# A change to a kernel

A Trainium2 kernel in Tile for eight cores. Each change is traced through the code before it is run; then its result is given, and at the end why.

## The inputs

From the reference program:

~~~python
kernel_name = 'mk_seq_postln_d1_jaxref_r8_88bb48'
~~~

The reference program's inputs, by name, type and shape, before any split over the cores:

~~~text
L0_attn_X: bfloat16 [8, 256, 256]
L0_attn_ln_g: bfloat16 [256]
L0_attn_ln_b: bfloat16 [256]
L0_attn_Wq: bfloat16 [256, 256]
L0_attn_bq: bfloat16 [256]
L0_attn_Wk: bfloat16 [256, 256]
L0_attn_bk: bfloat16 [256]
L0_attn_Wv: bfloat16 [256, 256]
L0_attn_bv: bfloat16 [256]
L0_attn_Wo: bfloat16 [256, 256]
L0_attn_bo: bfloat16 [256]
L0_ffn_gate_w: bfloat16 [64, 256]
L0_ffn_gate_up_proj: bfloat16 [64, 256, 192]
L0_ffn_down_proj: bfloat16 [64, 96, 256]
L0_ffn_shared_gate_w: bfloat16 [192, 256]
L0_ffn_shared_up_w: bfloat16 [192, 256]
L0_ffn_shared_down_w: bfloat16 [256, 192]
~~~

## The kernel

This version passes the check below.

~~~python
import numpy as np
import ml_dtypes
import concourse.bass as bass
from concourse import mybir
BF = mybir.dt.bfloat16
F32 = mybir.dt.float32
F16 = mybir.dt.float16
F32R = mybir.dt.float32r
ALU = mybir.AluOpType
ACTF = mybir.ActivationFunctionType
AX = mybir.AxisListType
CORES = ("core_a", "core_b", "hbm")
EPS = 1e-5
E, CAP, I = 64, 64, 96
EG = 8
def input_shard_spec():
    return {"L0_attn_X": (CORES, None, None), "L0_ffn_gate_up_proj": (CORES, None, None), "L0_ffn_down_proj": (CORES, None, None)}
def _consts():
    a = np.zeros((128, 520), np.float32)
    p = np.arange(128)[:, None]
    f = np.arange(128)[None, :]
    a[:, 0:128] = p == f
    a[:, 128:256] = 1.0
    a[:, 256:384] = np.where(f > p, -1e30, 0.0)
    a[:, 384:512] = np.where(f < p, -1e30, 0.0)
    q = np.arange(128)
    a[:, 512] = (q // 16) % 2 == 0
    a[:, 513] = (q // 16) % 2 == 1
    a[:, 514:516] = 0.25 * a[:, 512:514]
    a[:, 516] = q % 32 == 16
    a[:, 517] = q % 32 == 0
    c = np.zeros((128, 800), np.float32)
    c[:, 0:512] = np.tile(np.repeat(np.arange(64) + 1, 2), 4)[None, :]
    c[:, 512:640] = p < f
    c[:, 640:768] = (p % 8 == f % 8) & (p // 8 < f // 8)
    c[:, 768] = np.arange(128) // 2 + 1
    c[:, 769] = np.arange(128) % 2 == 0
    c[:, 770] = np.arange(128) % 2 == 1
    s = np.zeros((128, 2, 4, 64, 2), np.float32)
    for row in range(128):
        kind, el = (row % 32) // 16, row % 16
        s[row, el // 8, el % 8 // 2, :, el % 2] = -1.0 if kind else 2.0 * (np.arange(64) - 31)
    w = np.zeros((128, 15, 128), np.float32)
    w[:, 7] = p < f
    w[:, 8:] = 1.0
    return tuple(v.astype(ml_dtypes.bfloat16) for v in (a, c, s.reshape(128, 1024), w.reshape(128, 1920)))
def kernel(tc, ins, outs):
    nc = tc.nc
    out = outs[0]
    sp, act, dve, pool, pe = nc.sync, nc.scalar, nc.vector, nc.gpsimd, nc.tensor
    ca, cc_, cs_, cw_ = _consts()
    cadram = nc.inline_tensor(ca, name="kca")
    ccdram = nc.inline_tensor(cc_, name="kcc")
    csdram = nc.inline_tensor(cs_, name="kcs")
    cwdram = nc.inline_tensor(cw_, name="kcw")
    from contextlib import ExitStack
    with ExitStack() as st:
        sb = st.enter_context(tc.sbuf_pool(name="sb", bufs=1))
        pst = ExitStack()
        ps = pst.enter_context(tc.psum_pool(name="ps", bufs=1))
        st.enter_context(tc.manual_schedule())
        def T(shape, dt, name, **kw):
            return sb.tile(shape, dt, name=name, **kw)
        def PA(k, name):
            return ps.tile([128, 1024], F32, name=name, tag=f"A{k}")
        def PB(k, name):
            return ps.tile([128, 2, 512], F32, name=name, tag=f"B{k}")
        x = T([128, 2, 256], BF, "x")
        sp.dma_start(out=x[:], in_=ins["L0_attn_X"][0].rearrange("(i p) d -> p i d", p=128))
        ca_ = T([128, 520], BF, "ca")
        act.dma_start(out=ca_[:], in_=cadram[:, :])
        ident, ones, maskneg, maskT = (ca_[:, i * 128:(i + 1) * 128] for i in range(4))
        rows = T([1, 6, 256], BF, "rows")
        W = {n: T([128, 2, 256], F32R, n) for n in ("Wq", "Wk", "Wv", "Wo")}
        def ldrow(q, i, n):
            q.dma_start(out=rows[:, i, :], in_=ins["L0_attn_" + n][:].unsqueeze(0))
        def ldw(n):
            pool.dma_start(out=W[n][:], in_=ins["L0_attn_" + n][:, :].rearrange("(k p) d -> p k d", p=128))
        ldrow(act, 4, "bq")
        ldrow(act, 5, "bk")
        ldrow(sp, 0, "ln_g")
        ldrow(sp, 1, "ln_b")
        warm = T([128, 256], BF, "warm")
        dve.memset(warm[:], 1.0)
        pid = dve.partition_id()
        eps_w = T([1, 1], F32, "eps_w")
        dve.memset(eps_w[:], 0.0)
        act.activation(out=eps_w[:], in_=eps_w[:], func=ACTF.Exp)
        ldrow(sp, 2, "bv")
        ldrow(sp, 3, "bo")
        gw = T([64, 256], BF, "gw")
        sp.dma_start(out=gw[:], in_=ins["L0_ffn_gate_w"][:, :])
        cst = T([128, 800], BF, "cst")
        sp.dma_start(out=cst[:], in_=ccdram[:, :])
        iota, U, Lmat = cst[:, 0:512], cst[:, 512:640], cst[:, 640:768]
        sg = T([96, 2, 256], BF, "sg")
        sp.dma_start(out=sg[:], in_=ins["L0_ffn_shared_gate_w"][:, :].rearrange("(k p) d -> p k d", p=96))
        su = T([96, 2, 256], BF, "su")
        sp.dma_start(out=su[:], in_=ins["L0_ffn_shared_up_w"][:, :].rearrange("(k p) d -> p k d", p=96))
        sd = T([128, 2, 192], BF, "sd")
        sp.dma_start(out=sd[:], in_=ins["L0_ffn_shared_down_w"][:, :].rearrange("(k p) d -> p k d", p=128))
        bob = T([128, 256], BF, "bob")
        sp.dma_start(out=bob[:], in_=ins["L0_attn_bo"][:].unsqueeze(0).to_broadcast([128, 256]))
        xb = T([128, 2, 256], F32R, "xb")
        wgu = T([128, 2 * EG * 192 + 32], BF, "wgu")
        for k in range(2):
            sp.dma_start(out=wgu[:, k * EG * 192:(k + 1) * EG * 192].rearrange("p (e f) -> p e f", e=EG),
                         in_=ins["L0_ffn_gate_up_proj"][:, k * 128:(k + 1) * 128, :].rearrange("e p f -> p e f"))
        wdn = T([96, EG, 256], BF, "wdn")
        sp.dma_start(out=wdn[:], in_=ins["L0_ffn_down_proj"][:, :, :].rearrange("e p f -> p e f"))
        ahead = T([128, 8, 128], BF, "ahead")
        pid_sp = sp.partition_id()
        sp.dma_start(out=ahead[:].rearrange("p t f -> p (t f)"), in_=cwdram[:, bass.ds(pid_sp * 128, 1024)])
        xall = T([128, 8, 2, 256], BF, "xall")
        mfull = T([128, 8, 128], BF, "mfull")
        mwall = T([128, 8, 16], BF, "mwall")
        wwall = T([128, 8, 18], BF, "wwall")
        shall = T([96, 8, 512], BF, "shall")
        eall = [T([128, 8, 256], BF, f"eall{q}") for q in range(4)]
        p8all = T([128, 8, 256], BF, "p8all")
        fin = [T([128, 8, 256], BF, f"fin{i}") for i in range(2)]
        pw = T([1, 1], F32, "pw")
        pool.memset(pw[:], 1.0)
        mhalf = T([128, 2], F32, "mhalf")
        pool.memset(mhalf[:], -0.5)
        ldw("Wq")
        ldw("Wk")
        ldw("Wv")
        cc = st.enter_context(tc.collective(replica_groups=[list(range(8))], shared_outs=[xall[:], mfull[:], mwall[:], wwall[:], shall[:], p8all[:], *(t[:] for t in eall), fin[0][:], fin[1][:]], sems=13))
        sem_x0, sem_x1, sem_c, sem_m, sem_w, sem_s, sem_p, *sem_ef = cc.sems
        sem_e, sem_f = sem_ef[:4], sem_ef[4:]
        def warmup(tile, n):
            for _ in range(n):
                pe.matmul(tile, lhsT=warm[:, 0:128], rhs=warm[:], start=True, stop=True)
        def rstd(mv, rs):
            pool.tensor_scalar(out=mv[:, 1::2], in0=mv[:, 1::2], scalar1=EPS, scalar2=None, op0=ALU.add)
            pool.tensor_tensor(out=rs, in0=mv[:, 1::2], in1=mhalf[:, 0:rs.shape[-1]], op=ALU.pow)
        zt = []
        for k in range(2):
            zt.append(PA(k, f"zt{k}"))
        wu = PB(0, "wu")
        warmup(wu[:, 0, 0:256], 16)
        mv1 = T([128, 2, 2], F32, "mv1")
        rs1 = T([128, 2], F32, "rs1")
        z = [T([128, 256], F32R, f"z{i}") for i in range(2)]
        s6 = T([128, 2, 6], F32, "s6")
        for i in range(2):
            dve.bn_stats(out=s6[:, i], in_=x[:, i, :])
            dve.bn_aggr(out=mv1[:, i], in_=s6[:, i])
        rstd(mv1[:].rearrange("p i t -> p (i t)"), rs1[:])
        idf = T([128, 128], F32R, "idf")
        act.copy(out=idf[:], in_=ident)
        pcb = PB(1, "pc")
        pc = pcb[:, 0, :]
        cols = T([128, 12], F32, "cols")
        kcol = T([128, 6], F32, "kcol")
        dve.tensor_copy(out=kcol[:], in_=ca_[:, 512:518])
        def rowcols(c, i):
            for k in range(2):
                pe.matmul(pc[:, c + k:c + k + 1], lhsT=rows[:, i, k * 128:(k + 1) * 128], rhs=ones[0:1, 0:1], start=True, stop=True)
        rowcols(0, 0)
        rowcols(2, 1)
        warmup(wu[:, 0, 0:256], 4)
        dve.tensor_scalar(out=z[0][:], in0=x[:, 0, :], scalar1=mv1[:, 0, 0:1], scalar2=rs1[:, 0:1], op0=ALU.subtract, op1=ALU.mult)
        dve.tensor_scalar(out=z[1][:], in0=x[:, 1, :], scalar1=mv1[:, 1, 0:1], scalar2=rs1[:, 1:2], op0=ALU.subtract, op1=ALU.mult)
        dve.tensor_copy(out=cols[:, 0:4], in_=pc[:, 0:4])
        xT = T([128, 2, 256], F32R, "xT")
        for i in range(2):
            for k in range(2):
                pe.transpose(zt[k][:, i * 128:(i + 1) * 128].bitcast(F32R), z[i][:, k * 128:(k + 1) * 128], idf[:])
        rowcols(4, 4)
        rowcols(6, 5)
        warmup(wu[:, 0, 0:256], 4)
        act.activation(out=xT[:, 0, :], in_=zt[0][:, 0:256], func=ACTF.Identity, scale=cols[:, 0:1], bias=cols[:, 2:3])
        dve.tensor_scalar(out=xT[:, 1, :], in0=zt[1][:, 0:256], scalar1=cols[:, 1:2], scalar2=cols[:, 3:4], op0=ALU.mult, op1=ALU.add)
        xT0 = T([128, 2, 256], BF, "xT0")
        xps = zt[0][:, 512:768].bitcast(BF).rearrange("p (k t) -> p k t", k=2)
        for k in range(2):
            for i in range(2):
                pe.transpose(xps[:, k, i * 128:(i + 1) * 128], x[:, i, k * 128:(k + 1) * 128], ident)
        act.copy(out=xT0[:], in_=xps)
        biq = T([128, 2], F32, "biq")
        bik = T([128, 2, 2], F32, "bik")
        dve.tensor_scalar(out=biq[:], in0=pc[:, 4:6], scalar1=0.25, scalar2=None, op0=ALU.mult)
        for r in range(2):
            dve.tensor_scalar(out=bik[:, r], in0=pc[:, 6:8], scalar1=kcol[:, r:r + 1], scalar2=None, op0=ALU.mult)
        ldw("Wo")
        csel = T([128, 2, 4, 128], F32R, "csel")
        nmp = [T([128, 2, 128], BF, f"nmp{u}") for u in range(8)]
        for u in range(8):
            pool.memset(nmp[u][:], 0.0)
        QT = T([128, 2, 256], F32R, "QT")
        KT = [T([128, 256], F32R, f"KT{g}") for g in range(4)]
        P = [T([128, 4, 384], F16, f"P{g}") for g in range(4)]
        ntS = [T([128, 2, 128], BF, f"ntS{u}") for u in range(8)]
        va = T([128, 2, 16, 17], F16, "va")
        pool.memset(va[:, :, :, 16:17], 1.0)
        nA = iter(range(100))
        def nxtA(name):
            return PA(next(nA) % 2, name)
        def proj(G):
            pq, pk = PB(0, "pq"), PB(1, "pk")
            for t, n_ in ((pq, "Wq"), (pk, "Wk")):
                for k in range(2):
                    pe.matmul(t[:, 0, 0:256], lhsT=W[n_][:, k, 128 * G:128 * G + 128], rhs=xT[:, k, :], start=(k == 0), stop=(k == 1))
            return pq.rearrange("p a b -> p (a b)"), pk.rearrange("p a b -> p (a b)")
        def evq(pq, G):
            act.activation(out=QT[:, G, :], in_=pq[:, 0:256], func=ACTF.Identity, scale=0.25, bias=biq[:, G:G + 1])
        def evk(pk, G):
            for r in range(2):
                if G == 0:
                    dve.tensor_scalar(out=KT[2 * G + r][:], in0=pk[:, 0:256], scalar1=kcol[:, r:r + 1], scalar2=bik[:, r, G:G + 1], op0=ALU.mult, op1=ALU.add)
                else:
                    act.activation(out=KT[2 * G + r][:], in_=pk[:, 0:256], func=ACTF.Identity, scale=kcol[:, r:r + 1], bias=bik[:, r, G:G + 1])
        def diag(s):
            return s.rearrange("p (a b) -> p a b", b=128)[:, 0::2, :]
        def masks(s, m, stop, fill=0):
            for n in range(fill or 2):
                jj = n % 2
                pe.matmul(diag(s[:, jj * 512:jj * 512 + 384]), lhsT=ident, rhs=m.unsqueeze(1).to_broadcast([128, 2, 128]), start=fill > 0, stop=stop)
        def rows_of(u, jj):
            return slice(64 * (u % 2) + 32 * jj, 64 * (u % 2) + 32 * jj + 32)
        def p1mm(s, u, c):
            g = u // 2
            for jj in range(2):
                r = rows_of(u, jj)
                cs = slice(jj * 512 + 128 * c, jj * 512 + 128 + 256 * c)
                pe.matmul(s[:, cs], lhsT=QT[r, g // 2, c * 128:(c + 1) * 128], rhs=KT[g][r, 0:128 + 128 * c], start=(c == 0), stop=False)
        def p2mm(s, u, c):
            g = u // 2
            for jj in range(2):
                r = rows_of(u, jj)
                cs = slice(jj * 512 + 256 * c, jj * 512 + 256 + 128 * c)
                pe.matmul(s[:, cs], lhsT=KT[g][r, c * 128:(c + 1) * 128], rhs=QT[r, g // 2, 128 * c:256], start=(c == 0), stop=False)
        def heads2(s, lo, hi_):
            return s[:, 0:768].rearrange("p (a b) -> p a b", b=128)[:, lo // 128::4, :] if hi_ - lo == 128 else s[:, 128:896].rearrange("p (a b) -> p a b", b=256)[:, 0::2, :]
        def rowmax(s, u):
            nv = nmp[u][:].rearrange("p i (j c) -> p i j c", j=4)
            j = 2 * (u % 2)
            for i, (lo, hi_) in enumerate(((0, 128), (128, 384))):
                dve.tensor_reduce(out=nv[:, i, j:j + 2, 0:1], in_=heads2(s, lo, hi_), axis=AX.X, op=ALU.max, negate=True)
        sa, sb_ = {}, {}
        WoT = T([128, 2, 256], F32R, "WoT")
        xbT = T([128, 2, 256], F32R, "xbT")
        sdT = T([96, 2, 256], BF, "sdT")
        WG = T([128, 2, 64], F32R, "WG")
        def spare(s):
            return s.rearrange("p (a b) -> p a b", b=512)[:, :, 384:512]
        def side_in(h):
            for a in range(2):
                pe.transpose(spare(sa[h])[:, a].bitcast(F32R), W["Wo"][:, a, (h - 5) * 128:(h - 4) * 128], idf[:])
        def side_out(h):
            dve.tensor_copy(out=WoT[:, h - 5, :].rearrange("p (k d) -> p k d", k=2), in_=spare(sa[h]))
        def passes(first, second, fill=0):
            for u in second:
                sb_[u] = nxtA("s2") if u == 6 else PB(1 - u // 7 if u > 4 else u % 2, "s2").rearrange("p a b -> p (a b)")
            for u in first:
                sa[u] = nxtA("s1")
                if fill:
                    masks(sa[u], maskneg, True, fill)
                if u in (5, 6):
                    side_in(u)
            for c in range(2):
                for u in first:
                    p1mm(sa[u], u, c)
                for u in second:
                    p2mm(sb_[u], u, c)
            for u in second:
                submax(u)
            for u in first:
                masks(sa[u], maskneg, True)
            for u in second:
                masks(sb_[u], maskT, True)
            for u in first:
                rowmax(sa[u], u)
                if u in (5, 6):
                    side_out(u)
        def addmax(u, spare):
            nt = spare[:, 896:1024].bitcast(BF).rearrange("p (i q) -> p i q", i=2)
            for i in range(2):
                pe.transpose(nt[:, i, :], nmp[u][:, i, :], ident)
            r = slice(64 * (u % 2), 64 * (u % 2) + 64)
            act.copy(out=ntS[u][r], in_=nt[r])
        def submax(u):
            ss = sb_[u]
            for c in range(2):
                for jj in range(2):
                    r = rows_of(u, jj)
                    cs = slice(jj * 512 + 256 * c, jj * 512 + 256 + 128 * c)
                    pe.matmul(ss[:, cs], lhsT=ca_[r, 517:518].to_broadcast([32, 128]),
                              rhs=ntS[u][r].rearrange("p i q -> p (i q)")[:, 128 * c:256], start=False, stop=False)
        def expo(u):
            j = 2 * (u % 2)
            act.activation(out=P[u // 2][:, j:j + 2, :], in_=sb_[u].rearrange("p (a b) -> p a b", a=2)[:, :, 0:384], func=ACTF.Exp)
        def vproj():
            pv = PA(1, "pv")
            for i in range(2):
                pvi = pv[:, i * 512:i * 512 + 256]
                for k in range(2):
                    pe.matmul(pvi, lhsT=xT[:, k, i * 128:(i + 1) * 128], rhs=W["Wv"][:, k, :], start=(k == 0), stop=False)
                pe.matmul(pvi, lhsT=ones[0:1, :], rhs=rows[:, 2, :], start=False, stop=True)
            act.copy(out=va[:, :, :, 0:16], in_=pv.rearrange("p (i f) -> p i f", i=2)[:, :, 0:256].rearrange("p i (h d) -> p i h d", d=16))
        def attv(pa, g, i):
            for j in range(4):
                h = 8 * (g // 2) + 2 * j + g % 2
                src = ((0, 0),) if i == 0 else ((1, 0), (2, 1))
                o_ = pa[:, i * 512 + h * 17:i * 512 + h * 17 + 17]
                for n, (c, kt) in enumerate(src):
                    pe.matmul(o_, lhsT=P[g][:, j, c * 128:(c + 1) * 128], rhs=va[:, kt, h, :], start=(n == 0), stop=(n == len(src) - 1))
        pq, pk = proj(0)
        evq(pq, 0)
        evk(pk, 0)
        gst = T([64, 6], F32, "gst")
        gmv = T([64, 2], F32, "gmv")
        gwc = T([64, 256], F32R, "gwc")
        gT = T([128, 2, 64], F32R, "gT")
        dve.bn_stats(out=gst[:], in_=gw[:])
        dve.bn_aggr(out=gmv[:], in_=gst[:])
        dve.tensor_scalar(out=gwc[:], in0=gw[:], scalar1=gmv[:, 0:1], scalar2=None, op0=ALU.subtract)
        vproj()
        passes([0], [])
        passes([1], [])
        pq, pk = proj(1)
        passes([2], [])
        evq(pq, 1)
        evk(pk, 1)
        addmax(0, pq)
        for k in range(2):
            pe.transpose(pk[:, 512 + k * 64:512 + (k + 1) * 64].bitcast(F32R), gwc[:, k * 128:(k + 1) * 128], idf[0:64, 0:64])
        bocol = T([128, 2], F32, "bocol")
        for k in range(2):
            pe.matmul(pq[:, 768 + k:769 + k], lhsT=rows[:, 3, k * 128:(k + 1) * 128], rhs=ones[0:1, 0:1], start=True, stop=True)
        act.copy(out=bocol[:], in_=pq[:, 768:770])
        act.copy(out=gT[:].rearrange("p k e -> p (k e)"), in_=pk[:, 512:640])
        addmax(1, pk)
        parity = T([128, 2], F32, "parity")
        pool.tensor_copy(out=parity[:], in_=cst[:, 769:771])
        slotid = T([128, 1], F32, "slotid")
        pool.tensor_scalar(out=slotid[:], in0=cst[:, 768:769], scalar1=-32.0, scalar2=None, op0=ALU.add)
        sqb = T([128, 1], F32, "sqb")
        pool.tensor_scalar(out=sqb[:], in0=slotid[:], scalar1=slotid[:], scalar2=-1.0, op0=ALU.mult, op1=ALU.mult)
        pool.tensor_scalar(out=sqb[:], in0=sqb[:], scalar1=1.0, scalar2=None, op0=ALU.add)
        hz = T([96, 8, 64, 2], BF, "hz")
        pool.memset(hz[:], 0.0)
        pool.memset(wgu[:, 2 * EG * 192:], 0.0)
        for i in range(2):
            pool.tensor_tensor(out=xb[:, i, :], in0=x[:, i, :], in1=bob[:], op=ALU.add)
        for k in range(2):
            pool.tensor_scalar(out=xbT[:, k, :], in0=xT0[:, k, :], scalar1=bocol[:, k:k + 1], scalar2=None, op0=ALU.add)
        pool.dma_start(out=csel[:].rearrange("p a b c -> p (a b c)"), in_=csdram[:, :])
        for h in range(3, 8):
            passes([h], [h - 3])
            addmax(h - 1, sb_[h - 3])
            expo(h - 3)
        def attn_v(g):
            for i in range(2):
                attv(pat, g, i)
        passes([], [5])
        expo(5)
        passes([], [6])
        addmax(7, sb_[6])
        wgp = sb_[6][:, 384:512]
        for k in range(2):
            for m in range(2):
                pe.matmul(wgp[:, k * 64:(k + 1) * 64], lhsT=WoT[:, m, k * 128:(k + 1) * 128], rhs=gT[:, m, :], start=(m == 0), stop=(m == 1))
        dve.tensor_copy(out=WG[:].rearrange("p k e -> p (k e)"), in_=wgp)
        expo(6)
        pat = nxtA("pa")
        attn_v(0)
        attn_v(1)
        passes([], [7])
        expo(7)
        attn_v(2)
        wu = PB(1, "wu")
        warmup(wu[:, 0, 0:256], 6)
        attn_v(3)
        av = [T([128, 16, 16], F32R, f"av{i}") for i in range(2)]
        rc = T([128, 2, 16], F32, "rc")
        paa = pat.rearrange("p (i f) -> p i f", i=2)[:, :, 0:272].rearrange("p i (h c) -> p i h c", c=17)
        dve.reciprocal(out=rc[:].unsqueeze(3), in_=paa[:, :, :, 16:17])
        for i in range(2):
            dve.tensor_tensor(out=av[i][:], in0=paa[:, i, :, 0:16], in1=rc[:, i].unsqueeze(2).to_broadcast([128, 16, 16]), op=ALU.mult)
        pst.close()
        ps = st.enter_context(tc.psum_pool(name="ps2", bufs=1, reuse_waits="tile"))
        def P1(tag, name):
            return ps.tile([128, 512], F32, name=name, tag=f"t{tag}")
        tiles = [P1(k, f"first{k}") for k in range(8)]
        aT = [T([128, 2, 128], F32R, f"aT{i}") for i in range(2)]
        ys = [T([128, 256], F32, f"ys{i}") for i in range(2)]
        hi = [T([128, 256], BF, f"hi{i}") for i in range(2)]
        mv2 = [T([128, 2], F32, f"mv2{i}") for i in range(2)]
        rs2 = [T([128, 1], F32, f"rs2{i}") for i in range(2)]
        s62 = T([128, 2, 6], F32, "s62")
        sgT = T([128, 2, 192], BF, "sgT")
        suT = T([128, 2, 192], BF, "suT")
        mx = T([128, 2, 8], F32, "mx")
        nmx = T([128, 2], F32, "nmx")
        msk = T([128, 8, 2, 8], BF, "msk")
        ex = T([128, 2, 64], F32, "ex")
        sm = T([128, 2], F32, "sm")
        mwx = T([128, 8, 18], BF, "mwx")
        pool.memset(mwx[:, :, 16:18], 0.0)
        po, at, lg = tiles[0:2], tiles[4:6], [t[:, 0:64] for t in tiles[6:8]]
        wtb = tiles[2][:].bitcast(BF)
        flat = "p k t -> p (k t)"
        for i in range(2):
            pe.matmul(po[i][:, 0:256], lhsT=idf[:], rhs=xb[:, i, :], start=True, stop=False)
        for i in range(2):
            for k in range(2):
                pe.matmul(lg[i], lhsT=xbT[:, k, i * 128:(i + 1) * 128], rhs=gT[:, k, :], start=(k == 0), stop=False)
        for i in range(2):
            for k in range(2):
                pe.transpose(at[i][:, k * 128:(k + 1) * 128].bitcast(F32R), av[i][:].rearrange("p h d -> p (h d)")[:, k * 128:(k + 1) * 128], idf[:])
        def fill(n):
            warmup(tiles[3][:, 256:512], n)
        fill(3)
        act.copy(out=aT[0][:].rearrange(flat), in_=at[0][:, 0:256])
        dve.tensor_copy(out=aT[1][:].rearrange(flat), in_=at[1][:, 0:256])
        for i in range(2):
            for k in range(2):
                pe.matmul(po[i][:, 0:256], lhsT=aT[i][:, k, :], rhs=W["Wo"][:, k, :], start=False, stop=(k == 1))
            for k in range(2):
                pe.matmul(lg[i], lhsT=aT[i][:, k, :], rhs=WG[:, k, :], start=False, stop=(k == 1))
        for src, off in ((sg, 0), (su, 384)):
            for k in range(2):
                for m in range(2):
                    c = off + k * 192 + m * 96
                    pe.transpose(wtb[:, c:c + 96], src[:, m, k * 128:(k + 1) * 128], ident[0:96, 0:96])
        ce = "p (c e) -> p c e"
        def choose(i):
            dve.tensor_tensor(out=msk[:, :, i, :], in0=lg[i].rearrange(ce, e=8), in1=mx[:, i, 5:6].unsqueeze(2).to_broadcast([128, 8, 8]), op=ALU.is_ge)
        def stats(i):
            dve.bn_aggr(out=mv2[i][:], in_=s62[:, i])
            rstd(mv2[i], rs2[i][:])
        dve.bn_stats(out=s62[:, 0], in_=po[0][:, 0:256])
        dve.max(out=mx[:, 0, :], in_=lg[0])
        stats(0)
        choose(0)
        dve.max(out=mx[:, 1, :], in_=lg[1])
        dve.bn_stats(out=s62[:, 1], in_=po[1][:, 0:256])
        choose(1)
        stats(1)
        for i in range(2):
            act.copy(out=ys[i][:], in_=po[i][:, 0:256])
        act.copy(out=sgT[:].rearrange("p k m -> p (k m)"), in_=wtb[:, 0:384])
        act.copy(out=suT[:].rearrange("p k m -> p (k m)"), in_=wtb[:, 384:768])
        inc_m = cc.remote_dma_broadcast_einops(mwall[:], msk[:].rearrange("p c i e -> p c (i e)"), remote_sem=sem_m, rearrange="R p S f -> S p R f")
        inc_x = [None, None]
        def normed(i):
            dve.tensor_scalar(out=hi[i][:], in0=ys[i][:], scalar1=mv2[i][:, 0:1], scalar2=rs2[i][:], op0=ALU.subtract, op1=ALU.mult)
            inc_x[i] = cc.remote_dma_broadcast_einops(xall[:, :, i, :], hi[i][:], remote_sem=(sem_x0, sem_x1)[i], repeat="R p f -> S p R f")
        normed(0)
        sdps = tiles[6][:, 256:512].bitcast(BF).rearrange("p (a d) -> p a d", a=2)
        for a in range(2):
            for k in range(2):
                pe.transpose(sdps[0:96, a, k * 128:(k + 1) * 128], sd[:, k, a * 96:(a + 1) * 96], ident)
        fill(1)
        fill(4)
        normed(1)
        hT = T([128, 2, 256], BF, "hT")
        mskm = T([128, 2, 64], BF, "mskm")
        hAB = T([128, 2, 256], BF, "hAB")
        shAB = T([96, 2, 256], BF, "shAB")
        def turn(i):
            hTp = P1(4 + i, f"hTp{i}")[:].bitcast(BF)
            for k in range(2):
                pe.transpose(hTp[:, k * 128:(k + 1) * 128], hi[i][:, k * 128:(k + 1) * 128], ident)
            act.copy(out=hT[:, :, i * 128:(i + 1) * 128], in_=hTp[:, 0:256].rearrange("p (k t) -> p k t", k=2))
        def shared(i):
            for dst, wT in ((gu0, sgT), (gu1, suT)):
                for m in range(2):
                    for k in range(2):
                        c = i * 256 + m * 128
                        pe.matmul(dst[:, c:c + 128], lhsT=wT[:, k, m * 96:(m + 1) * 96], rhs=hT[:, k, i * 128:(i + 1) * 128], start=(k == 0), stop=(k == 1))
        turn(0)
        fill(2)
        def weights():
            dve.reciprocal(out=sm[:], in_=sm[:])
            dve.tensor_tensor(out=mwx[:, :, 0:16].rearrange("p c (i e) -> p i c e", e=8), in0=ex[:].rearrange("p i (c e) -> p i c e", e=8),
                              in1=sm[:].unsqueeze(2).unsqueeze(3).to_broadcast([128, 2, 8, 8]), op=ALU.mult)
            return cc.remote_dma_broadcast_einops(wwall[:], mwx[:], remote_sem=sem_w, rearrange="R p S f -> S p R f")
        shid = T([96, 512], BF, "shid")
        shg = T([96, 512], BF, "shg")
        cc.wait_inc(sem_m, inc_m, acquire=[mwall[:]])
        ma = mwall[:].rearrange("p r f -> p (r f)")
        tct = P1(2, "tct")
        pe.matmul(tct[:, 0:1], lhsT=ma, rhs=ones[:, 0:1], start=True, stop=True)
        tcs = T([128, 1], BF, "tcs")
        dve.tensor_copy(out=tcs[:], in_=tct[:, 0:1])
        dve.tensor_copy(out=mskm[:].rearrange("p i (c e) -> p c i e", e=8), in_=msk[:])
        inc_c = cc.remote_dma_broadcast_einops(mfull[:], mskm[:].rearrange("p i e -> p (i e)"), remote_sem=sem_c, repeat="R p f -> S p R f")
        for i in range(2):
            dve.tensor_scalar(out=nmx[:, i:i + 1], in0=mx[:, i, 0:1], scalar1=rs2[i][:], scalar2=-1.0, op0=ALU.mult, op1=ALU.mult)
        level = T([1, 1], mybir.dt.int32, "level")
        palt = P1(3, "palt")
        pal = palt[:, 0:128]
        pe.matmul(pal, lhsT=U, rhs=ma, start=True, stop=False)
        turn(1)
        for i in range(2):
            act.activation(out=ex[:, i, :], in_=lg[i], func=ACTF.Exp, bias=nmx[:, i:i + 1], scale=rs2[i][:], accum_out=sm[:, i:i + 1])
        slw = T([1, 1], F32, "slw")
        act.activation(out=slw[:], in_=pw[:], func=ACTF.Silu)
        pe.matmul(pal, lhsT=tcs[:].to_broadcast([128, 128]), rhs=Lmat, start=False, stop=True)
        before = tct[0:1, 8:16]
        pe.matmul(before, lhsT=tcs[:], rhs=Lmat[:, 72:80], start=True, stop=True)
        gu0 = P1(0, "gu0")[0:96]
        gu1 = P1(1, "gu1")[0:96]
        shared(0)
        shared(1)
        act.activation(out=shg[:], in_=gu0, func=ACTF.Silu)
        act.copy(out=sdT[:], in_=sdps[0:96])
        pall = T([128, 16, 8], BF, "pall")
        dve.scalar_tensor_tensor(out=pall[:].rearrange("p t e -> p (t e)"), in0=pal, scalar=1.0, in1=ma, op0=ALU.add, op1=ALU.mult)
        D = [None] * 16
        order = [0, 2, 4, 6, 8, 1, 3, 5, 7]
        rest = list(range(9, 16))
        flat_m = mfull[:].rearrange("p r f -> p (r f)")
        def tile_mask(t):
            return mfull[:, t // 2, t % 2 * 64:t % 2 * 64 + 64]
        far = [T([128, 64], F32, f"far{s}") for s in range(2)]
        def chosen(s):
            dve.tensor_scalar(out=far[s][:], in0=flat_m[:, bass.ds(pid * 64 + 512 * s, 64)], scalar1=-65.0, scalar2=34.0, op0=ALU.mult, op1=ALU.add)
        def positions(s, bank):
            bp = P1(bank, f"bp{s}")[:, 0:64]
            n = 8 * s + 8
            for t in range(n):
                pe.matmul(bp, lhsT=ones if t < 8 * s else ahead[:, 15 * s + 7 - t - 7 * s, :], rhs=tile_mask(t), start=(t == 0), stop=(t == n - 1))
            posk = T([128, 4, 2, 16], F32R, f"posk{s}")
            g4 = "p (t e) -> p t e"
            dve.scalar_tensor_tensor(out=posk[:, :, 0], in0=bp.rearrange(g4, t=4), scalar=66.0, in1=far[s][:].rearrange(g4, t=4), op0=ALU.min, op1=ALU.add)
            dve.tensor_tensor(out=posk[:, :, 1], in0=posk[:, :, 0].bitcast(F32), in1=posk[:, :, 0].bitcast(F32), op=ALU.mult)
            return posk
        def turned(s, posk, bank):
            ptp = P1(bank, f"ptp{s}")[:, 0:128]
            pe.transpose(ptp.bitcast(F32R), posk[:].rearrange("p t k e -> p (t k e)"), idf[:])
            posT = T([128, 128], F32R, f"posT{s}")
            if s:
                dve.tensor_copy(out=posT[:], in_=ptp)
            else:
                act.copy(out=posT[:], in_=ptp)
            return posT
        DT = [[[T([128, 2, 2, 128], BF, f"DT{s}{b}_{t}") for t in range(4)] for b in range(2)] for s in range(2)]
        def spread(s, b, posT, banks, which=(0, 1, 2, 3)):
            ts = {t: P1(k, f"dt{k}") for t, k in zip(which, banks)}
            for cp in range(2):
                for jj in range(2):
                    for t in which:
                        r = slice(32 * t, 32 * t + 32)
                        c = (2 * cp + jj) * 128
                        pe.matmul(ts[t][:, c:c + 128], lhsT=csel[r, cp, 2 * b + jj, :], rhs=posT[r, :], start=True, stop=True)
            for t in which:
                d = DT[s][b][t][:].rearrange("p c j t -> p (c j t)")
                if t % 2 == 0 and s == 0:
                    act.activation(out=d, in_=ts[t][:], func=ACTF.Relu, bias=sqb[:])
                else:
                    dve.tensor_scalar(out=d, in0=ts[t][:], scalar1=sqb[:], scalar2=0.0, op0=ALU.add, op1=ALU.max)
        def onehot(t):
            if D[t] is None:
                D[t] = T([128, 4, 64, 2], BF, f"D{t}")
            dve.tensor_tensor(out=D[t][:], in0=pall[:, t].rearrange("p (j h) -> p j h", h=2).unsqueeze(2).to_broadcast([128, 4, 64, 2]),
                              in1=iota.rearrange("p (j s h) -> p j s h", j=4, h=2), op=ALU.is_equal)
        gx = [P1(4 + k, f"gx{k}") for k in range(2)]
        def gather(t, first, last):
            for k in range(2):
                pe.matmul(gx[k][:], lhsT=xall[:, t // 2, t % 2, k * 128:(k + 1) * 128],
                          rhs=D[t][:].rearrange("p j s h -> p (j s h)"), start=first, stop=last)
        def slotw(t, b, first=False, last=False):
            for j in range(2):
                pe.matmul(bw[b][:, j, :], lhsT=D[t][:, 2 * b + j].rearrange("p s h -> p (s h)"), rhs=wwall[:, t // 2, t % 2 * 8 + 4 * b + 2 * j:t % 2 * 8 + 4 * b + 2 * j + 2],
                          start=first and j == 0, stop=last and j == 1)
        onehot(order[0])
        onehot(order[1])
        with nc.allow_low_precision(reason="whole numbers"):
            dve.tensor_reduce(out=level[:], in_=before, axis=AX.X, op=ALU.min)
        dve.tensor_scalar(out=mwx[0:1, :, 16:17], in0=level[:].unsqueeze(1).to_broadcast([1, 8, 1]), scalar1=64, scalar2=None, op0=ALU.min)
        for t in order[2:4]:
            onehot(t)
        inc_w = weights()
        onehot(order[4])
        cc.wait_inc(sem_x0, inc_x[0], acquire=[xall[:, :, 0, :]])
        for t in order[:5]:
            gather(t, t == order[0], False)
        for t in order[5:]:
            onehot(t)
        dve.tensor_tensor(out=shid[:], in0=shg[:], in1=gu1, op=ALU.mult)
        inc_s = cc.remote_dma_broadcast_einops(shall[:], shid[:], remote_sem=sem_s, repeat="R p f -> S p R f")
        cc.wait_inc(sem_x1, inc_x[1], acquire=[xall[:, :, 1, :]])
        gather(order[5], False, False)
        cc.wait_inc(sem_c, inc_c, acquire=[mfull[:]])
        cc.wait_inc(sem_w, inc_w, acquire=[wwall[:]])
        bw = [P1(t, f"bwp{t}")[:, 0:4].rearrange("p (j h) -> p j h", h=2) for t in (2, 7)]
        for b in range(2):
            slotw(order[0], b, True)
        gather(order[6], False, False)
        chosen(0)
        mine = "p (s r) d -> p s (r d)"
        dve.tensor_copy(out=hAB[:], in_=xall[:].rearrange("p r i d -> p r (i d)").rearrange(mine, s=2)[:, :, bass.ds(pid * 256, 256)])
        room8 = T([1, 1], mybir.dt.int32, "room8")
        with nc.allow_low_precision(reason="whole numbers"):
            dve.tensor_reduce(out=room8[:], in_=wwall[0:1, :, 16], axis=AX.X, op=ALU.min)
        gather(order[7], False, False)
        for t in rest:
            D[t] = T([128, 4, 64, 2], BF, f"D{t}")
        eng = (mybir.EngineType.PE, mybir.EngineType.DVE)
        fewest = nc.values_load(level[0:1, 0:1], engines=eng, min_val=0, max_val=1024,
                                skip_runtime_bounds_check_because="a count of tokens")
        with tc.If(fewest < 64, preferred_fallthrough_block=False) as cmp:
            for t in rest:
                onehot(t)
            for t in rest:
                gather(t, False, False)
            for t in rest:
                slotw(t, 0)
                slotw(t, 1)
        gather(order[8], False, True)
        for t in order[1:]:
            slotw(t, 0, last=t == order[8])
        gxs = [T([128, 2, 2, 2, 64], BF, f"gxs{b}") for b in range(2)]
        gxv = [gx[k][:].rearrange("p (j s h) -> p j h s", j=4, h=2) for k in range(2)]
        for b in range(2):
            act.copy(out=gxs[b][:, 0], in_=gxv[0][:, 2 * b:2 * b + 2])
            dve.tensor_copy(out=gxs[b][:, 1], in_=gxv[1][:, 2 * b:2 * b + 2])
        gps, ups = ([P1(((0, 1), (6, 3))[b][a], f"gu2{a}{b}")[0:128, 0:256].rearrange("p (e s) -> p e s", e=4) for b in range(2)] for a in range(2))
        def gateup(b):
            for off, dst in ((0, gps[b]), (96, ups[b])):
                for k in range(2):
                    for e in range(4):
                        c = (k * EG + 4 * b + e) * 192 + off
                        pe.matmul(dst[:, e, :], lhsT=wgu[:, c:c + 128], rhs=gxs[b][:, k, e // 2, e % 2, :], start=(k == e == 0), stop=(k == 1 and e == 3))
        sgm = T([96, 8, 64], BF, "sgm")
        eos = [T([128, 256], BF, f"eos{q}") for q in range(4)]
        inc_e = [None] * 4
        bws = [T([128, 2], F32, f"bws{b}") for b in range(2)]
        bwt = T([128, 4, 2], F32, "bwt")
        def hidden(b):
            act.activation(out=sgm[:, 4 * b:4 * b + 4, :], in_=gps[b][0:96], func=ACTF.Silu)
            for h in range(2):
                dve.tensor_tensor(out=hz[:, 4 * b + h:4 * b + 4:2, :, h], in0=sgm[:, 4 * b + h:4 * b + 4:2, :], in1=ups[b][0:96, h::2, :], op=ALU.mult)
        def slotw_sum(b):
            dve.tensor_tensor(out=bwt[:, 2 * b:2 * b + 2], in0=bw[b], in1=parity[:].unsqueeze(1).to_broadcast([128, 2, 2]), op=ALU.mult)
            dve.tensor_reduce(out=bws[b][:].unsqueeze(2), in_=bwt[:, 2 * b:2 * b + 2], axis=AX.X, op=ALU.add)
        def down(q):
            eo = P1(4 + q % 2, "eo")
            for h in range(2):
                e = 2 * q + h
                pe.matmul(eo[:, 0:256], lhsT=hz[:, e].rearrange("p s h -> p (s h)"), rhs=wdn[:, e, :], start=(h == 0), stop=(h == 1))
            w = bws[q // 2][:, q % 2:q % 2 + 1]
            if q % 2 == 0:
                act.activation(out=eos[q][:], in_=eo[:, 0:256], func=ACTF.Copy, scale=w)
            else:
                dve.tensor_scalar(out=eos[q][:], in0=eo[:, 0:256], scalar1=w, scalar2=None, op0=ALU.mult)
            inc_e[q] = cc.remote_dma_broadcast_einops(eall[q][:], eos[q][:], remote_sem=sem_e[q], repeat="R p f -> S p R f")
        gateup(0)
        slotw_sum(0)
        hidden(0)
        gateup(1)
        posk = positions(0, 0)
        hidden(1)
        down(0)
        down(1)
        cc.wait_inc(sem_s, inc_s, acquire=[shall[:]])
        dve.tensor_copy(out=shAB[:], in_=shall[:].rearrange(mine, s=2)[:, :, bass.ds(pid * 256, 256)])
        for t in order[1:]:
            slotw(t, 1, last=t == order[8])
        slotw_sum(1)
        posT = turned(0, posk, 1)
        d8 = P1(6, "d8")[:].bitcast(BF)[:, 0:512]
        for j in range(4):
            pe.transpose(d8[:, j * 128:(j + 1) * 128], D[8][:, j].rearrange("p s h -> p (s h)"), ident)
        d8T = T([128, 4, 128], BF, "d8T")
        act.copy(out=d8T[:].rearrange("p j t -> p (j t)"), in_=d8)
        down(2)
        down(3)
        acc = [None, None]
        def residual(s, start, stop):
            pe.matmul(acc[s], lhsT=ident, rhs=hAB[:, s, :], start=start, stop=stop)
        def shared_down(s, start):
            for m in range(2):
                pe.matmul(acc[s], lhsT=shAB[:, s, m * 128:(m + 1) * 128], rhs=sdT[:, m, :], start=start and m == 0, stop=False)
        def combine(s, q, last=False):
            for c in range(8):
                pe.matmul(acc[s], lhsT=DT[s][q // 2][c // 2][:, c % 2, q % 2, :], rhs=eall[q][:, c, :], start=False, stop=last and c == 7)
        bank3 = P1(3, "bank3")
        acc[1], p8 = bank3[:, 0:256], bank3[:, 256:512]
        shared_down(1, True)
        for q in range(4):
            cc.wait_inc(sem_e[q], inc_e[q], acquire=[eall[q][:]])
        more = nc.values_load(room8[0:1, 0:1], engines=eng, min_val=0, max_val=1024,
                              skip_runtime_bounds_check_because="a count of tokens")
        with tc.If(more < 64, preferred_fallthrough_block=False) as cmp:
            chosen(1)
            posB = turned(1, positions(1, 2), 2)
            for b in range(2):
                for t in range(4):
                    spread(1, b, posB, (2,), (t,))
            for q in range(4):
                combine(1, q)
        residual(1, False, True)
        spread(0, 0, posT, (0, 1, 6, 7))
        for j in range(4):
            pe.matmul(p8, lhsT=d8T[:, j, :], rhs=eos[j][:], start=(j == 0), stop=(j == 3))
        part = T([128, 256], BF, "part")
        act.copy(out=part[:], in_=p8)
        inc_p = cc.remote_dma_broadcast_einops(p8all[:], part[:], remote_sem=sem_p, repeat="R p f -> S p R f")
        acc[0] = P1(2, "acc0")[:, 0:256]
        residual(0, True, False)
        shared_down(0, False)
        spread(0, 1, posT, (0, 1, 4, 5))
        epsb = T([128, 1], F32, "epsb")
        pool.memset(epsb[:], EPS)
        act.activation(out=slw[:], in_=pw[:], func=ACTF.Sqrt)
        o = [T([128, 256], BF, f"o{i}") for i in range(3)]
        mv3 = T([128, 3, 2], F32, "mv3")
        rs3 = T([128, 3], F32, "rs3")
        s63 = T([128, 3, 6], F32, "s63")
        inc_f = [None, None]
        def finish(i):
            dve.bn_stats(out=s63[:, i], in_=acc[i])
            dve.bn_aggr(out=mv3[:, i], in_=s63[:, i])
            if i:
                rstd(mv3[:, i], rs3[:, i:i + 1])
            else:
                act.activation(out=rs3[:, i:i + 1], in_=mv3[:, i, 1:2], func=ACTF.Sqrt, bias=epsb[:])
                dve.reciprocal(out=rs3[:, i:i + 1], in_=rs3[:, i:i + 1])
            dve.tensor_scalar(out=o[i][:], in0=acc[i], scalar1=mv3[:, i, 0:1], scalar2=rs3[:, i:i + 1], op0=ALU.subtract, op1=ALU.mult)
            if i < 2:
                inc_f[i] = cc.remote_dma_broadcast_einops(fin[i][:], o[i][:], remote_sem=sem_f[i], repeat="R p f -> S p R f")
        finish(1)
        for q in range(4):
            combine(0, q, q == 3)
        acc.append(P1(0, "acc8")[:, 0:256])
        pe.matmul(acc[2], lhsT=ident, rhs=xall[:, 4, 0, :], start=True, stop=False)
        for m in range(2):
            pe.matmul(acc[2], lhsT=shall[:, 4, m * 128:(m + 1) * 128], rhs=sdT[:, m, :], start=False, stop=False)
        cc.wait_inc(sem_p, inc_p, acquire=[p8all[:]])
        for r in range(8):
            pe.matmul(acc[2], lhsT=ident, rhs=p8all[:, r, :], start=False, stop=r == 7)
        finish(0)
        finish(2)
        act.copy(out=slw[:], in_=o[0][0:1, 0:1])
        tiles_out = out.rearrange("b (h p) d -> p (b h) d", p=128)
        cc.wait_inc(sem_f[1], inc_f[1], acquire=[fin[1][:]])
        act.dma_start(out=tiles_out[:, 9:16], in_=fin[1][:, 1:8])
        act.dma_start(out=out[4, 0:128, :], in_=o[2][:])
        cc.wait_inc(sem_f[0], inc_f[0], acquire=[fin[0][:]])
        sp.dma_start(out=tiles_out[:, 0:8], in_=fin[0][:])
~~~

## The check

Each version is built for the chip and then run in the instruction-level simulator with its race detector on. The run must end, and the outputs must be finite and agree with the reference within bounds. A version can fail by a data race, a semaphore race, a deadlock, NaN or inf, wrong values, a read of memory that it has not written, or a refusal by the build. The simulator fills memory that was never written with NaN and refuses most reads of bytes that still belong to an earlier tile. Tile gives a tile its slot at its first write; tiles of one tag take their slots in the order in which the code first writes them, while other ready work may be reordered; a deadlock over slots is found when the kernel is built.

## Change 1, to the kernel above

~~~diff
--- before.py
+++ after.py
@@ -248,17 +248,25 @@
             return s.rearrange("p (a b) -> p a b", b=512)[:, :, 384:512]
         def side_in(h):
             for a in range(2):
+                if h == 3:
+                    pe.transpose(spare(sa[h])[:, a, 0:64].bitcast(F32R), gwc[:, a * 128:(a + 1) * 128], idf[0:64, 0:64])
+                    pe.matmul(spare(sa[h])[:, a, 64:65], lhsT=rows[:, 3, a * 128:(a + 1) * 128], rhs=ones[0:1, 0:1], start=True, stop=True)
+                    continue
                 pe.transpose(spare(sa[h])[:, a].bitcast(F32R), W["Wo"][:, a, (h - 5) * 128:(h - 4) * 128], idf[:])
         def side_out(h):
+            if h == 3:
+                dve.tensor_copy(out=bocol[:].unsqueeze(2), in_=spare(sa[h])[:, :, 64:65])
+                dve.tensor_copy(out=gT[:], in_=spare(sa[h])[:, :, 0:64])
+                return
             dve.tensor_copy(out=WoT[:, h - 5, :].rearrange("p (k d) -> p k d", k=2), in_=spare(sa[h]))
         def passes(first, second, fill=0):
             for u in second:
-                sb_[u] = nxtA("s2") if u == 6 else PB(1 - u // 7 if u > 4 else u % 2, "s2").rearrange("p a b -> p (a b)")
+                sb_[u] = nxtA("s2") if u == 6 else PB(u // 7 if u > 4 else 1 - u % 2, "s2").rearrange("p a b -> p (a b)")
             for u in first:
                 sa[u] = nxtA("s1")
                 if fill:
                     masks(sa[u], maskneg, True, fill)
-                if u in (5, 6):
+                if u in (3, 5, 6):
                     side_in(u)
             for c in range(2):
                 for u in first:
@@ -273,10 +281,10 @@
                 masks(sb_[u], maskT, True)
             for u in first:
                 rowmax(sa[u], u)
-                if u in (5, 6):
+                if u in (3, 5, 6):
                     side_out(u)
-        def addmax(u, spare):
-            nt = spare[:, 896:1024].bitcast(BF).rearrange("p (i q) -> p i q", i=2)
+        def addmax(u, tile, c=896):
+            nt = tile[:, c:c + 128].bitcast(BF).rearrange("p (i q) -> p i q", i=2)
             for i in range(2):
                 pe.transpose(nt[:, i, :], nmp[u][:, i, :], ident)
             r = slice(64 * (u % 2), 64 * (u % 2) + 64)
@@ -322,17 +330,15 @@
         passes([1], [])
         pq, pk = proj(1)
         passes([2], [])
+        bocol = T([128, 2], F32, "bocol")
         evq(pq, 1)
+        passes([3], [])
+        addmax(0, pq)
         evk(pk, 1)
-        addmax(0, pq)
-        for k in range(2):
-            pe.transpose(pk[:, 512 + k * 64:512 + (k + 1) * 64].bitcast(F32R), gwc[:, k * 128:(k + 1) * 128], idf[0:64, 0:64])
-        bocol = T([128, 2], F32, "bocol")
-        for k in range(2):
-            pe.matmul(pq[:, 768 + k:769 + k], lhsT=rows[:, 3, k * 128:(k + 1) * 128], rhs=ones[0:1, 0:1], start=True, stop=True)
-        act.copy(out=bocol[:], in_=pq[:, 768:770])
-        act.copy(out=gT[:].rearrange("p k e -> p (k e)"), in_=pk[:, 512:640])
-        addmax(1, pk)
+        addmax(1, pq, 768)
+        passes([], [0])
+        addmax(2, sb_[0])
+        expo(0)
         parity = T([128, 2], F32, "parity")
         pool.tensor_copy(out=parity[:], in_=cst[:, 769:771])
         slotid = T([128, 1], F32, "slotid")
@@ -348,7 +354,7 @@
         for k in range(2):
             pool.tensor_scalar(out=xbT[:, k, :], in0=xT0[:, k, :], scalar1=bocol[:, k:k + 1], scalar2=None, op0=ALU.add)
         pool.dma_start(out=csel[:].rearrange("p a b c -> p (a b c)"), in_=csdram[:, :])
-        for h in range(3, 8):
+        for h in range(4, 8):
             passes([h], [h - 3])
             addmax(h - 1, sb_[h - 3])
             expo(h - 3)
@@ -359,19 +365,19 @@
         expo(5)
         passes([], [6])
         addmax(7, sb_[6])
-        wgp = sb_[6][:, 384:512]
+        expo(6)
+        pat = nxtA("pa")
+        passes([], [7])
+        expo(7)
+        wgp = pat[:, 384:512]
         for k in range(2):
             for m in range(2):
                 pe.matmul(wgp[:, k * 64:(k + 1) * 64], lhsT=WoT[:, m, k * 128:(k + 1) * 128], rhs=gT[:, m, :], start=(m == 0), stop=(m == 1))
         dve.tensor_copy(out=WG[:].rearrange("p k e -> p (k e)"), in_=wgp)
-        expo(6)
-        pat = nxtA("pa")
         attn_v(0)
         attn_v(1)
-        passes([], [7])
-        expo(7)
         attn_v(2)
-        wu = PB(1, "wu")
+        wu = PB(0, "wu")
         warmup(wu[:, 0, 0:256], 6)
         attn_v(3)
         av = [T([128, 16, 16], F32R, f"av{i}") for i in range(2)]
~~~

### Trace

1. The diff, hunk by hunk.
   - `side_in(3)`: two F32R transposes of `gwc` into columns 0:64 of the spare areas of `sa[3]`, and two K=1 matmuls into column 64.
   - `side_out(3)`: two DVE copies to `bocol` and `gT`.
   - `passes`: the B tag parity of `sb_` is flipped; the side tests admit 3.
   - `addmax`: parameter renamed, column offset `c` added.
   - Main sequence: `bocol` is allocated earlier; `passes([3], [])` and `passes([], [0])` are split out; both early `addmax` calls use `pq`; the old `pk`/`pq` side work is removed.
   - The loop starts at 4.
   - Tail: `wgp` moves to `pat[:, 384:512]`, `passes([], [7])` moves ahead of it, and `wu` goes to tag B0.

2. A tags. `nxtA` counts sa0 A0, sa1 A1, sa2 A0, sa3 A1, sa4 A0, sa5 A1, sa6 A0, sa7 A1, sb6 A0, pat A1. The sequence is the old one. Does sa5 on A1 overtake a read of sa3? `side_out(3)` is emitted at the end of `passes([3], [])`, before sa5's first write in `side_in(5)`. pat follows sa7, whose last reader is `rowmax(sa[7], 7)`, in trip h=7. Both orders hold.

3. B tags. `PB(u // 7 if u > 4 else 1 - u % 2, ...)` gives sb0 B1, sb1 B0, sb2 B1, sb3 B0, sb4 B1, sb5 B0, sb7 B1. sb0 replaces `pk`, whose last use is now `evk(pk, 1)`, emitted before `passes([], [0])`. sb1 replaces `pq`, last used by `addmax(1, pq, 768)`, also earlier. sb7 replaces sb4, finished by `expo(4)` at h=7. `wu` on B0 replaces sb5, finished by `expo(5)`. No tile is used after its successor's first write, so no slot cycle forms.

4. Running maxima. `submax(0)` reads `ntS[0]`, written by `addmax(0, pq)` before `passes([], [0])`. `submax(1)` at h=4 reads `ntS[1]`, written by `addmax(1, pq, 768)`. At h=4 `addmax(3, sb_[1])` follows `rowmax(3)`. At h=7 `addmax(6, sb_[4])` precedes `submax(6)`, and `addmax(7, sb_[6])` precedes `submax(7)`. Each producer comes first.

5. `addmax` bounds. `pq[:, 768:896]` is 128 fp32 words, or 256 bf16 elements, reshaped to two blocks of 128. It is disjoint from 896:1024, though in the same bank. The ACT copy of the first pair and the PE write of the second are different engines on one tile's bank, which generated waits serialize.

6. New names and operands. `bocol` exists before `side_out(3)` is called; `gT` and `gwc` are earlier still. Copy shapes are [128,2,1] to [128,2,1] and [128,2,64] to [128,2,64], each with one PSUM input. Pool reads `bocol` for `xbT` only after the DVE copy in program order. `gT` feeds `wgp` much later. Renaming `spare` to `tile` in `addmax` just removes a shadowing of the function.

7. `wgp` inside pat. `attv` reaches column i*512 + 271 at most, so 384:512 is free. Could a start flag destroy a partial sum? The four `wgp` matmuls finish before `attn_v(0)` is emitted, and the k=1 start clears bits over k=0's already completed sums. The Trainium skill's PSUM page says a first matmul clears bits, not data. The DVE copy out of bank 0 and the i=0 attention matmuls into it are serialized as a cross-engine pair. `WoT` comes from `side_out(5)` and `side_out(6)`, both earlier.

8. Written bits in sa3. The side results land at columns 384..448 of each bank, then `p1mm` with `start=(c == 0)` clears the bits of the bank but keeps the data; no later matmul names those columns. Masks touch 0:128 and 256:384. Values are right if the PE writes do not collide.

9. Do these PE writes share a row tile? The old `side_in(5)` and `side_in(6)` transposes contract over all 128 partitions, overlapping every row group. The new ones do not: `gwc` has 64 partitions (rows 0..63), and `lhsT=rows[:, 3, ...]` has one partition (row tile 0). The next PE writes to sa3 are `p1mm(sa[3], 3, c)`, with `rows_of(3, 0)` = 64..95 into bank 0 and `rows_of(3, 1)` = 96..127 into bank 1.

10. PE order at that point: a=0 transpose rows 0..63 bank 0; a=0 matmul row tile 0 bank 0; the same two for a=1 in bank 1; `p1mm` jj=0 rows 64..95 bank 0, 128 columns; `p1mm` jj=1 rows 96..127 bank 1. The bank 1 pair has only one instruction between, itself in a third row group. All cover 128 output partitions, so all four quadrants are shared.

11. Does a wait separate them? QT and KT for group 0 were awaited by `passes([0], [])` onward, and no reader of sa3 lies between. Two TensorE instructions receive queue order only. The Trainium skill's TensorE page says matmuls in distinct row groups run concurrently, a few ns apart at the start; its PSUM page says different row tiles may not access one bank at the same time and that software must order them. In-order starts and ends do not prevent that overlap.

12. Did the removed placement have this? There the `gwc` transposes went to `pk` bank 1 and the bo matmuls to `pq` bank 1, next to 128-row `addmax` transposes, with no disjoint row tile. Elsewhere `p1mm`, `p2mm` and `submax` keep one row tile per bank, and `spread` gives each row tile its own PSUM tile. The conflict is new.

13. Ranking. Slots, data order, shapes and sums all close. The one open fault is the unordered pair in sa3 in `passes([3], [])`: row tile 0 against row tiles 64 and 96 in the same banks. The forecast is a PSUM bank conflict reported there; the doubt is whether the detector distinguishes row tiles within one queue.

Verdict before the run: it fails with a data race (chance of passing: 42 in 100).

### Result

The version failed with a data race.

~~~text
concourse.bass_interp.WorkerRaceCondition: Worker process crashed during simulation: 1 (exit code 1), 2 (exit code 1), 3 (exit code 1), 4 (exit code 1), 5 (exit code 1), 6 (exit code 1), 7 (exit code 1), 8 (exit code 1)
Worker 1 raised bass_rust.PsumBankConflict: PSUM bank conflict (core 0): PE WRITE(s1_341) and the earlier PE WRITE(s1_341) both use PSUM bank 2, partitions 0-31, and nothing orders them: the earlier instruction is PE instruction #119 and engine PE is only synchronized with PE instructions through #104. PSUM collision: two Tensor Engine matmuls from different row tiles (stationary operands at SBUF partitions 0 and 64, tiling mode 32x128) write the same PSUM bank quadrant (partitions 0-127 and 0-127) without ordering. The PE array runs different row tiles of one tiling mode concurrently; on trn2 [cut]
Prior Instruction I-343 :  PE Matmult out=[dt.float32@s1_341_set+448:[[1024, 128], [1, 1]]] in=[dt.bfloat16@ca_104_set+128:[[520, 1], [1, 1]], dt.bfloat16@rows_106_set+768:[[1536, 1], [1, 128]]] start_tensor_calc=True stop_tensor_calc=True tile_size=(32, 128) tile_position=(0, 0) ldweights=False  layer=timed_kernel
Current Instruction I-346 :  PE Matmult out=[dt.float32@s1_341_set:[[1024, 128], [1, 128]]] in=[dt.float32r@KT1_261_set+16384:[[256, 32], [1, 128]], dt.float32r@QT_259_set+32768:[[512, 32], [1, 128]]] start_tensor_calc=True stop_tensor_calc=False tile_size=(32, 128) tile_position=(64, 0)  layer=timed_kernel
Prior Instruction Traceback:
File "kernel.py", line 335, in kernel
passes([3], [])
File "kernel.py", line 270, in passes
side_in(u)
File "kernel.py", line 253, in side_in
pe.matmul(spare(sa[h])[:, a, 64:65], lhsT=rows[:, 3, a * 128:(a + 1) * 128], rhs=ones[0:1, 0:1], start=True, stop=True)
E
~~~

## Trying a fix

Steps 9 to 11 found it: I-343 is the bo matmul (row tile 0, column 448), I-346 the `p1mm` at position 64, both in `s1_341`. Bank 1 repeats it at 96. The side writes need another bank; `pq` columns 512:642 are free.

~~~diff
--- before.py
+++ after.py
@@ -250,12 +250,12 @@
             for a in range(2):
                 if h == 3:
-                    pe.transpose(spare(sa[h])[:, a, 0:64].bitcast(F32R), gwc[:, a * 128:(a + 1) * 128], idf[0:64, 0:64])
-                    pe.matmul(spare(sa[h])[:, a, 64:65], lhsT=rows[:, 3, a * 128:(a + 1) * 128], rhs=ones[0:1, 0:1], start=True, stop=True)
+                    pe.transpose(pq[:, 512 + a * 64:512 + (a + 1) * 64].bitcast(F32R), gwc[:, a * 128:(a + 1) * 128], idf[0:64, 0:64])
+                    pe.matmul(pq[:, 640 + a:641 + a], lhsT=rows[:, 3, a * 128:(a + 1) * 128], rhs=ones[0:1, 0:1], start=True, stop=True)
                     continue
                 pe.transpose(spare(sa[h])[:, a].bitcast(F32R), W["Wo"][:, a, (h - 5) * 128:(h - 4) * 128], idf[:])
         def side_out(h):
             if h == 3:
-                dve.tensor_copy(out=bocol[:].unsqueeze(2), in_=spare(sa[h])[:, :, 64:65])
-                dve.tensor_copy(out=gT[:], in_=spare(sa[h])[:, :, 0:64])
+                dve.tensor_copy(out=bocol[:], in_=pq[:, 640:642])
+                dve.tensor_copy(out=gT[:].rearrange("p k e -> p (k e)"), in_=pq[:, 512:640])
                 return
             dve.tensor_copy(out=WoT[:, h - 5, :].rearrange("p (k d) -> p k d", k=2), in_=spare(sa[h]))
~~~

In `pq` bank 1 every side write starts at row 0, and the DVE copies are emitted before `addmax(0, pq)` writes columns 896:1024. Then `sa[3]` receives only `p1mm` and masks, like `sa[4]`. No tile or PSUM space is added, and `sb_[1]` still takes B0 after the last use of `pq`. The remaining doubt is the mix of 64-row and one-row writes in one bank, and a later fault that the race hid. Chance of passing: 85 in 100.

The patched version passed the check.

The run confirms that taking the side writes out of `sa[3]` removes the reported race and that no other fault shows; it was not run on a chip. This is a cure: the matmuls now write a bank that `p1mm` does not use. The patch gives up the spare columns of `sa[3]`, and `addmax(0, pq)` now shares a bank with the DVE copies.

## Why change 1 failed

By the message and the Trainium skill's PSUM page, different row tiles of one tiling mode must not write one bank quadrant unordered, even at disjoint columns. Before the change the `bo` matmuls wrote `pq`, away from `p1mm`. On a chip, where the two overlap, that page measures error 1004 at four or more fp32 columns per matmul and silently wrong sums at 1 to 2. Here one matmul writes 1 column and the other 128.

The trace in hindsight. Steps 9 to 11 decided it, and they hold for the one-partition matmuls. Recounted: in bank 0 two emitted instructions, the a=1 transpose and matmul, lie between the pair, and in bank 1 one, as step 10 says. The result settles step 13's doubt: the detector does tell row tiles apart within one queue. Step 9 puts the 64-row transposes beside the matmuls without weighing the tiling mode, while the page and the message both speak of one mode. The patched version moves transposes and matmuls together.

To carry over. When a small matmul is moved into a spare corner of a PSUM tile, compare its stationary operand's start partition and tiling mode with the neighbouring matmuls in that bank; different row tiles of one mode that write the same 32-partition quadrant of a bank need a wait or an explicit drain between them, or separate banks, even at disjoint columns.
